# A change to a kernel

A Trainium2 kernel in raw Bass. Each change is traced through the code before it is run; then its result is given, and at the end why.

## The inputs

From the reference program:

~~~python
kernel_name = 'mk_seq_preln_d2_jaxref_r8_5be24e'
~~~

The reference program's inputs, by name, type and shape:

~~~text
L0_attn_hidden_states: float32 [4, 256, 512]
L0_attn_in_proj_w: float32 [18560, 512]
L0_attn_conv_w: float32 [10240, 1, 4]
L0_attn_conv_b: float32 [10240]
L0_attn_dt_bias: float32 [128]
L0_attn_A_log: float32 [128]
L0_attn_D: float32 [128]
L0_attn_norm_w: float32 [8192]
L0_attn_out_proj_w: float32 [512, 8192]
L0_ffn_c1_w: float32 [16, 512]
L0_ffn_c2_w: float32 [1792, 16]
L0_ffn_w1: float32 [1792, 512]
L0_ffn_w2t: float32 [1792, 512]
L1_attn_Wq_c: float32 [192, 512]
L1_attn_bq_c: float32 [192]
L1_attn_Wq_up: float32 [6144, 192]
L1_attn_bq_up: float32 [6144]
L1_attn_Wkv_c: float32 [128, 512]
L1_attn_bkv_c: float32 [128]
L1_attn_Wkv_up: float32 [8192, 64]
L1_attn_bkv_up: float32 [8192]
L1_attn_Wo: float32 [512, 128]
L1_attn_bo: float32 [512]
L1_ffn_weight: float32 [512, 512]
L1_ffn_bias: float32 [512]
L1_ffn_centroids: float32 [64, 512]
L1_ffn_assignments: int32 [512]
~~~

## The kernel

This version passes the check below. Parts that the changes do not touch are left out, as marked.

~~~python
from contextlib import ExitStack
import concourse.bass as bass
from concourse import mybir
ALU = mybir.AluOpType
ACT = mybir.ActivationFunctionType
F32 = mybir.dt.float32
BF16 = mybir.dt.bfloat16
F32R = mybir.dt.float32r
I32 = mybir.dt.int32
AX_X = mybir.AxisListType.X
P = 128
D = 512
KD = D // P
TOK = 1024
NB, SEQ = 4, 256
CH = 128
NU = TOK // CH
HALF = TOK // 2
# ... lines 19 to 25 left out
EPS = 1e-5
F1, SP1 = 1792, 32
FT1 = F1 // P
QF = F1 // 4
NF = 2 * FT1
RANK = 16
NH, QL, KVL, DN, DR, DV = 32, 192, 64, 128, 64, 128
# ... lines 33 to 38 stand in the diff
BCAT = 4
QUERY_AT = {2: (0, 2), 3: (0, 3), 4: (1, 0), 5: (1, 1), 7: (1, 2)}
QUERY_AT.update({2 * NB * i + v: (i + (v > 1), j) for i in range(1, NPAIR) for v, j in ((1, 3), (3, 0), (5, 1), (7, 2))
                 if i + (v > 1) < NPAIR})
WO_TO = ((A, C, E, T), (Y0, Y1, T, S))
class Link:
    def __init__(self, eng, sem):
        self.eng, self.sem, self.at, self.n = eng, sem, 0, 0
    def __call__(self, ins):
        self.n += 1
        ins.then_inc(self.sem, 1)
        self.eng.wait_ge(self.sem, self.at + self.n)
def bass_layers(nc, d, out):
    with ExitStack() as ctx:
# ... lines 53 to 56 left out
        PS = ctx.enter_context(nc.psum_tensor("PS", [P, 8, 512], F32))
        x = sb("x", [P, KD, TOK])
        sq = sb("sq", [P, KD, TOK])
        xnh = sb("xnh", [P, KD, TOK], F32R)
        xnl = sb("xnl", [P, KD, TOK], F32R)
# ... lines 62 to 68 left out
        identF, causal, onesD, ones = (cst[:, n * P:(n + 1) * P] for n in range(4))
# ... lines 70 to 115 left out
        r2.at = early
        dtv, dte, dtu, dtm, dtl, cum = (r2(TOK) for _ in range(6))
        logs = r2(TOK)
# ... lines 119 to 123 left out
        xn = r(KD, TOK)
        sdn = r(TOK)
        LNW = r.at
        r = Room()
        r.at = LNW
# ... lines 129 to 140 left out
        hs = r(2, HALF)
        r = Room()
        r.at = LNW
        w_qc = r(KD, QL)
        w_kvc = r(KD, P)
        projected = r.at
        bq = r(2)
        bkv = r(1)
        bv = r(NH)
        bvs = r(1)
# ... lines 151 to 158 stand in the diff
        qcB = r(TOK)
        kv = r(TOK)
        rounded_off = r.at
        osum = r(TOK)
        lasting = r.at
        kvT = r(NU, KVL)
        w_v = r(2, DV)
# ... lines 166 to 171 stand in the diff
        mxv = r(4, 2)
# ... lines 173 to 179 stand in the diff
        bd = r(KD)
        asg = r(D, dt=I32)
        iop = r(1)
        assert r.at <= projected
        r.at = chosen
        w_d = r(KD, D)
        asf = r(D)
        oneh = r(D)
        assert r.at <= rounded_off
        r.at = lasting
        lg = r(HALF)
        es = r(NU, NC)
        cmx = r(NU)
        csum = r(NU)
        hit = r(NU, NC)
        qsel = r(NU)
        diag = r(NU, P)
        csel = r(1)
        rsel = r(KD)
        qrow = r(TOK)
# ... lines 200 to 210 stand in the diff
        def query_bank(i, j):
            return C if i == 0 and j == 1 else A
        def half(h):
            return slice(h * HALF, (h + 1) * HALF)
        def col(n):
            return slice(n * P, (n + 1) * P)
        def chunk(h, c):
            return slice(h * HALF + c * P, h * HALF + (c + 1) * P)
        def in_chunks(v):
            return v.rearrange("p k (c t) -> p k c t", t=P)
        def wide_row(first, at):
            return PS[:, first:first + 4, at:at + P].unsqueeze(1).to_broadcast([P, KD, 4, P])
# ... lines 223 to 251 left out
        def _(sp):
# ... lines 253 to 258 left out
            for dst, name in ((prm, "prm"), (prm_bc, "prm_bc")):
                sp.dma_start(dst, d[name]).then_inc(s["prm_in"], 16)
            def w_load(order, block):
                sp.wait_ge(s["wlo"], order)
                sp.dma_start(w_raw, d["w_xg"][block]).then_inc(s["w_in"], 16)
            def wo_load(q):
                sp.wait_ge(s["wolo"], q)
                sp.dma_start(wo_raw, d["w_o"][q]).then_inc(s["wo_in"], 16)
# ... lines 267 to 269 left out
            sp.dma_start(wo_raw, d["w_o"][0]).then_inc(s["wo_in"], 16)
            w_load(1, 1)
            w_load(2, 2)
            sp.wait_ge(s["logs"], 1)
            sp.dma_start(decay, logs).then_inc(s["scr"], 16)
            sp.wait_ge(s["scr"], 16)
            rows(0, 0)
            rows(1, 1)
            def group(g, first=False, final=False):
                for i in range(TPG):
# ... lines 280 to 286 left out
                    sp.wait_ge(s["exps"], 3 * t + 3)
                    if t + 2 < NT:
                        rows(k, t + 2)
                    elif not k:
                        sp.dma_start(x[:, 0:2], d["x"][:, 0:2]).then_inc(s["rows0"], 16)
                    else:
                        for h in range(2):
                            sp.dma_start(x[:, 2:4, half(h)], d["x"][:, 2:4, half(h)]).then_inc(s[f"x_in{h}"], 16)
            groups(group)
            sp.wait_ge(s["c1_set"], 1)
            for n in range(4):
                sp.dma_start(c2[32 * n:32 * n + RANK], d["c2"]).then_inc(s["c2_in"], 16)
            for n in range(4):
# ... lines 300 to 327 stand in the diff
                    for dst, name in ((w_c, "w_c"), (w_d, "w_d"), (bd, "bd"), (asg[0:NC], "asg"), (iop, "iop")):
                        sp.dma_start(dst, d[name]).then_inc(s["d_in"], 16)
            for h, name in enumerate(("x4p", "x4")):
                for m in range(KD):
                    sp.wait_ge(s[name], m + 1)
                    sp.dma_start(out[:, m, half(h)], x[:, m, half(h)]).then_inc(s["out"], 16)
            sp.wait_ge(s["out"], 16 * 2 * KD)
        @block.gpsimd
        def _(po):
            freed_first(po, "pool")
            nc.gpsimd.memset(sumsq, 0.0).then_inc(s["ssz"], 1)
            po.wait_ge(s["ssz"], 1)
            po.wait_ge(s["ln_var"], 2)
            nc.gpsimd.memset(sq[:, :, :], 0.0).then_inc(s["sq_set"], 1)
            def low(order):
                po.wait_ge(s["whi"], order + 1)
                k = (order + 1) % 2
                nc.gpsimd.tensor_tensor(wl[:, k], w_raw, wh[:, k].bitcast(F32), ALU.subtract).then_inc(s["wlo"], 1)
            def from_end(t, k):
                po.wait_ge(s[f"rows{k}"], 16 * (t // 2) + 16)
                end = rowB[:, 2 * k:2 * k + 2].rearrange("p h (b t) -> p b t h", t=SEQ)[:, :, CH - 1]
                nc.gpsimd.tensor_tensor(fromend[:, k], end, aT[:, 0::2, 2 * t:2 * t + 2], ALU.subtract).then_inc(s["fromend"], 1)
            def squares(t):
                po.wait_ge(s["sqd"], t + 2)
                po.wait_ge(s["ssq"], t + 1)
                nc.gpsimd.tensor_tensor(sumsq, sumsq, ysq, ALU.add).then_inc(s["ssq"], 1)
            def z_low(t, k):
                po.wait_ge(s["zhi"], t + 1)
                nc.gpsimd.tensor_tensor(zl[:, k], zt[:, k], zh[:, k].bitcast(F32), ALU.subtract).then_inc(s["zlo"], 1)
            def wo_low(q, low=wol[:, :, :], high=woh[:, :, :]):
                po.wait_ge(s["wohi"], q + 1)
# ... lines 359 to 379 left out
            po.wait_ge(s["ln_l"], 2)
            nc.gpsimd.memset(dtm, 1.0).then_inc(s["dt_set"], 1)
            low(1)
            low(2)
            po.wait_ge(s["dt_sb"], 3)
            groups(group)
            for n in range(2 * KD):
                h, m = divmod(n, KD)
                if n == 0:
                    po.wait_ge(s["rows0"], 16 * (NT // 2) + 16)
                if m == 0:
                    po.wait_ge(s[f"x_in{h}"], 32)
                po.wait_ge(s["ol_m"], n + 1)
                nc.gpsimd.tensor_tensor(x[:, m, half(h)], x[:, m, half(h)], sq[:, m, half(h)], ALU.add).then_inc(s["x1"], 1)
            nc.gpsimd.memset(c2, 0.0)
            nc.gpsimd.memset(c1, 0.0).then_inc(s["c1_set"], 1)
            po.wait_ge(s["c2_in"], 16 * 4)
            nc.gpsimd.tensor_copy(c2r, c2).then_inc(s["c2_r"], 1)
            po.wait_ge(s["c2_r"], 1)
            R = slice(HP, P)
            nc.gpsimd.tensor_tensor(c2r[R], c2[R], c2r[R].bitcast(F32), ALU.subtract).then_inc(s["c2_r"], 1)
            for h in range(2):
                po.wait_ge(s["ln_h"], h + 3)
                nc.gpsimd.tensor_tensor(xnl[:, :, half(h)], xn[:, :, half(h)], xnh[:, :, half(h)].bitcast(F32), ALU.subtract)\
                    .then_inc(s["ln_l"], 1)
            def rest(n, part, high, low):
                k, c = n % 2, slice(part * KD * P, (part + 1) * KD * P)
                po.wait_ge(s[high], n + 1)
                nc.gpsimd.tensor_tensor(wl[:, k, c], w_f[:, k, c], wh[:, k, c].bitcast(F32), ALU.subtract)\
                    .then_inc(s[low], 1)
# ... lines 410 to 419 stand in the diff
        @block.tensor
        def _(pe):
            mm = nc.tensor.matmul
            def narrow(bank, at, ones_of, v, h):
                for k in range(v.shape[1]):
                    for c in range(4):
                        last = mm(PS[32 * c:32 * c + 32, bank, at:at + P], ones_of[:, 0:32], v[:, k, chunk(h, c)],
                                  start=(k == 0), stop=(k == v.shape[1] - 1))
                return last
            def widen(first, at, v):
                for c in range(4):
                    R = slice(32 * c, 32 * c + 1)
                    last = mm(PS[:, first + c, at:at + P], ones[R], v[R], start=True, stop=True)
                return last
            def widen_pair(j, v):
                for q in range(2):
                    c = 2 * q + j
                    R = slice(32 * c, 32 * c + 1)
# ... lines 438 to 472 left out
            def split(bank, terms):
                for n, (ah, al, bh, bl) in enumerate(terms):
                    mm(PS[:, bank], ah, bh, start=(n == 0), stop=False)
                    mm(PS[:, bank], ah, bl, start=False, stop=False)
                    last = mm(PS[:, bank], al, bh, start=False, stop=(n == len(terms) - 1))
                return last
# ... lines 479 to 687 left out
            def down(n):
                k, at = n % 2, n % FT1
# ... lines 690 to 710 left out
            for n in range(NF):
                if n + 1 < NF:
                    hidden(n + 1)
                if n == 0:
                    pe.wait_ge(s["mT"], 2 * NU)
# ... lines 716 to 718 left out
                if n == FT1 + 3:
                    pe.wait_ge(s["ln_m"], 5)
                    widen_pair(0, sdn[:, col(0)]).then_inc(s["rows_w"], 1)
                if n == FT1 + 4:
                    pe.wait_ge(s["rows_w"], 2)
                    widen_pair(1, sdn[:, col(0)]).then_inc(s["ln_mw"], 1)
# ... lines 725 to 727 left out
                if n == FT1 + 9:
                    pe.wait_ge(s["ln_rc"], 5)
                    widen_pair(0, sdn[:, col(2)]).then_inc(s["rows_w"], 1)
                if n == FT1 + 10:
                    pe.wait_ge(s["rows_w"], 3)
                    widen_pair(1, sdn[:, col(2)]).then_inc(s["ln_rw"], 1)
                down(n)
            def latent_A(h, bank):
# ... lines 736 to 742 stand in the diff
            def keys_turned():
# ... lines 744 to 770 stand in the diff
                pe.wait_ge(s["ql"], 4 * i + b // 2 * 2 + hh + 1)
                if w >= 2:
                    pe.wait_ge(s["p_e"], w - 1)
                elif w == 0:
                    pe.wait_ge(s["qc_l"], 3)
                    pe.wait_ge(s["ql"], 2)
                if w == 2 * NB // 2:
                    pe.wait_ge(s["qc_l"], 6)
                for q in range(2):
                    to, c, keys = PS[:, C + w % 2, q * SEQ:(q + 1) * SEQ], col(2 * b + q), slice(b * SEQ, (b + 1) * SEQ)
                    mm(to, qh[i % 2][:, hh, c], kvh[:, keys], start=True, stop=False)
                    mm(to, qh[i % 2][:, hh, c], kvl[:, keys], start=False, stop=False)
                    last = mm(to, ql[i % 2][:, hh, c], kvh[:, keys], start=False, stop=True)
                last.then_inc(s["s_ps"], 1)
            def turn_p(w):
                pe.wait_ge(s["p_n"], w + 1)
# ... lines 787 to 793 stand in the diff
                                                   pr[:, w % 4, q, col(kt)], identF)
                last.then_inc(s["pT_ps"], 1)
            def values(g, i, v):
# ... lines 797 to 818 stand in the diff
                    pe.wait_ge(s["x3"], KD)
                else:
                    pe.wait_ge(s["pT"], NV - 1)
# ... lines 822 to 828 stand in the diff
            mean(2, 1)
            mean_wide(2, 1)
            fold(1)
            latent_B(0, C)
            spread(2, 1)
            latent_kv(0, E)
            spread_wide(2, 1)
# ... lines 836 to 863 stand in the diff
                    pe.wait_ge(s["dn_b"], n - 1)
                project(KD + m if h else C + m % 2, w_d[:, :, col(m)], h).then_inc(s["dn_ps"], 1)
            def logits(h):
                for k in range(KD):
                    for q in range(2):
                        tokens = slice(h * HALF + q * SEQ, h * HALF + (q + 1) * SEQ)
                        last = mm(PS[q * NC:(q + 1) * NC, A, h * SEQ:(h + 1) * SEQ], w_c[:, k], xn[:, k, tokens],
# ... lines 871 to 919 left out
        def _(ac):
# ... lines 921 to 944 left out
            def high(order):
# ... lines 946 to 948 left out
            def fall_of(t, k, hh):
# ... lines 950 to 953 left out
                for u in range(NU):
                    last = act(PS[:, LB + u // 4, col(u % 4)], rowB[:, 2 * k + hh, col(u)], ACT.Relu, scale=-1.0,
                               bias=aT[:, u, 2 * t + hh:2 * t + hh + 1])
# ... lines 957 to 959 left out
            def exp_of(t, k):
                ac.wait_ge(s["fromend"], t + 1)
                ac.wait_ge(s["used"], 3 * t + 3)
                for b in range(NB):
                    for hh in range(2):
                        last = act(PS[:, LB + b // 2, col(2 * hh + b % 2)], rowB[:, 2 * k + hh, col(2 * b + 1)], ACT.Exp,
                                   bias=fromend[:, k, b, hh:hh + 1])
# ... lines 967 to 994 left out
            def group(g, first=False, final=False):
                for i in range(TPG):
# ... lines 997 to 1044 left out
                    if i in (BCAT - 1, BCAT) and not final:
                        ac.wait_ge(s["g_ps"], t + 2)
                        high(x_order(g, i + 1, final) if side == 0 else bc_order(g))
# ... lines 1048 to 1050 left out
                    if k:
                        if not (first and i < 2):
                            ac.wait_ge(s["o_ps"], 2 * t - 2)
                        z_high(t - 1, 0)
                        wo_high(PPG * g + i // 2)
            high(0)
            ac.wait_ge(s["first_in"], 16 * 2)
# ... lines 1058 to 1065 stand in the diff
            for m in range(2):
                c_bc(0, m)
            for q in range(2):
                ac.wait_ge(s["dt_T"], q + 1)
                act(dtT[:, 4 * q:4 * q + 4], PS[:, YB + q].rearrange("p (u h) -> p u h", u=4), ACT.Copy).then_inc(s["dt_sb"], 1)
            high(2)
            th_bc(0, 0)
            ac.wait_ge(s["dt_T"], 3)
            act(aT.rearrange("p (q u) h -> p q (u h)", q=2), pair_of(YB), ACT.Copy).then_inc(s["dt_sb"], 1)
# ... lines 1075 to 1086 left out
            def last_high(h):
                ac.wait_ge(s["o_ps"], 2 * NT - 4)
                ac.wait_ge(s["zd"], NT + h)
                act(zh[:, 1, half(h)], zt[:, 1, half(h)], ACT.Copy).then_inc(s["zhi"], 1)
            def last_root(h):
                ac.wait_ge(s["f0_ps"], h + 1)
                act(sd[:, col(h)], PS[:, LB + h, col(2)], ACT.Sqrt, bias=epsc, scale=1.0 / INTER0).then_inc(s["f0_sd"], 1)
            def t1_high(h, bank):
                ac.wait_ge(s["c1_ps"], h + 1)
                act(t1h[:, half(h)], PS[:, bank], ACT.Copy).then_inc(s["t1h"], 1)
# ... lines 1097 to 1115 left out
            def mask_part(v):
                u, q = divmod(v, 2)
                ac.wait_ge(s["first_ps"], v + 1)
                act(maskT[:, q * FT1 // 2:(q + 1) * FT1 // 2, col(u)],
                    PS[:, Y0:Y0 + 2].rearrange("p q (c t) -> p (q c) t", t=P)[:, 0:FT1 // 2], ACT.Relu).then_inc(s["mT"], 1)
            def rounded(n, part, done):
# ... lines 1122 to 1125 left out
                act(wh[:, k, c], w_f[:, k, c], ACT.Copy).then_inc(s["fw2h" if part else "fw1h"], 1)
            for v in range(2 * NU):
# ... lines 1128 to 1132 left out
                if v in (4, 8):
                    h = v // 4 - 1
                    ac.wait_ge(s["ln_xn"], h + 3)
                    act(xnh[:, :, half(h)], xn[:, :, half(h)], ACT.Copy).then_inc(s["ln_h"], 1)
# ... lines 1137 to 1140 left out
            for n in range(NF):
# ... lines 1142 to 1146 left out
                act(zh[:, n % 2, 0:HALF], hs[:, n % 2], ACT.Copy).then_inc(s["hs_h"], 1)
# ... lines 1148 to 1152 left out
                    square(2, 0)
                if n == FT1 + 7:
                    root(2, 0, T, 2 * P)
            def latent_A(h, bank):
                ac.wait_ge(s["qc_ps"], 3 * h + 1)
                act(qcA[:, half(h)], PS[:, bank], ACT.Identity, bias=bq[:, 0:1]).then_inc(s["qc"], 1)
# ... lines 1159 to 1170 stand in the diff
                ac.wait_ge(s["qc"], 3 * h + 3)
                act(kvh[:, half(h)], kv[:, half(h)], ACT.Copy).then_inc(s["qc_h"], 1)
# ... lines 1173 to 1186 stand in the diff
                    ac.wait_ge(s["pT_ps"], w - 3)
                for q in range(2):
                    last = act(pr[:, w % 4, q], PS[:, C + w % 2, q * SEQ:(q + 1) * SEQ], ACT.Exp,
                               bias=nmx[:, w % 4, q:q + 1], scale=float(DN + DR) ** -0.5,
                               accum_out=rs[:, w % 4, q:q + 1])
                last.then_inc(s["p_e"], 1)
            def copy(w):
                ac.wait_ge(s["pT_ps"], w + 1)
                if w >= 4:
                    ac.wait_ge(s["pv_ps"], w // 2 - 1)
                act(pT[:, w % 4], PS[:, T + w % 2].rearrange("p (a b) -> p a b", a=2), ACT.Copy).then_inc(s["pT"], 1)
# ... lines 1198 to 1207 stand in the diff
            fold(1)
            square(2, 1)
            latent_B(0, C)
            root(2, 1, Y0)
# ... lines 1212 to 1237 stand in the diff
            def dense(m):
                ac.wait_ge(s["dn_ps"], m + 1)
                act(dn[:, m, half(0)], PS[:, C + m % 2], ACT.Identity, bias=bd[:, m:m + 1]).then_inc(s["dn_b"], 1)
            act(sdn[:, HALF:HALF + 1], epsc, ACT.Sqrt)
            mean(3, 0, A)
            square(3, 0)
            root(3, 0, A)
            mean(3, 1, Y0)
# ... lines 1246 to 1257 left out
        def _(ve):
            V = nc.vector
            freed_first(ve, "dve")
            tt, ts, stt = V.tensor_tensor, V.tensor_scalar, V.scalar_tensor_tensor
# ... lines 1262 to 1268 left out
            def inverse(n, h, sd=sdn):
                ve.wait_ge(s["ln_sd"], 2 * n + h + 1)
                V.reciprocal(sd[:, col(2 + h)], sd[:, col(2 + h)]).then_inc(s["ln_rc"], 1)
# ... lines 1272 to 1283 left out
            V.memset(ones, 1.0).then_inc(s["dt_set"], 1)
# ... lines 1285 to 1289 left out
            V.tensor_copy(wh[:, 0, w0], w_dt).then_inc(s["dt_set"], 1)
            ve.wait_ge(s["dt_set"], 2)
            tt(wl[:, 0, w0], w_dt, wh[:, 0, w0].bitcast(F32), ALU.subtract).then_inc(s["dt_set"], 1)
# ... lines 1293 to 1298 left out
            ts(prm[:, :, 0:5], prm[:, :, 0:5], 0.5, None, ALU.mult)
            ts(prm[:, :, 6:7], prm[:, :, 6:7], 0.5, None, ALU.mult)
            ts(prm_bc[:, :, 0:5], prm_bc[:, :, 0:5], 0.5, None, ALU.mult).then_inc(s["prm"], 1)
            ve.wait_ge(s["dt_A"], 1)
            less = hv[:, 3:4]
            link(ts(less, hv[:, 2:3], -1.0, None, ALU.mult))
            for h in range(2):
                ve.wait_ge(s["dt_ps"], h + 1)
                ts(dtv[:, half(h)], PS[:, LB + h], hv[:, 0:1], None, ALU.add).then_inc(s["dt_v"], 1)
# ... lines 1308 to 1318 stand in the diff
            for u in range(NU):
                last = V.tensor_tensor_scan(cum[:, col(u)], dtm[:, col(u)], dtv[:, col(u)], 0.0, ALU.mult, ALU.add)
            link(last)
            ts(logs, cum, less, None, ALU.mult).then_inc(s["logs"], 1)
            def quarters(v):
                return v.rearrange("p (q b t) -> p q b t", q=2, t=SEQ)
            def tap(a, bank, w, k, done, order):
# ... lines 1326 to 1328 left out
                ins = stt(o, pair_of(bank).rearrange("p q (b t) -> p q b t", t=SEQ)[:, :, :, :SEQ - k], w[:, 3 - k:4 - k], o,
                          ALU.mult, ALU.add)
                ins.then_inc(s["tap"] if k < 3 else done, 1)
            def gate(n, k):
                ve.wait_ge(s["th_g"], n + 1)
                stt(both(sg[:, k]), both(sg[:, k]), 1.0, pair_of(GB if n else YB), ALU.add, ALU.mult).then_inc(s["sgd"], 1)
            def silu_x(n, k):
                ve.wait_ge(s["th_x"], n + 1)
                stt(xs[:, k], thx, 1.0, xs[:, k], ALU.add, ALU.mult).then_inc(s["xs"], 1)
# ... lines 1338 to 1341 left out
            def silu_bc(g, m):
                ve.wait_ge(s["th_bc"], 2 * g + m + 1)
                stt((Bs, Cs)[m], (thx if g == 0 and m == 0 else thc), 1.0, (Bs, Cs)[m], ALU.add, ALU.mult).then_inc(s["bcs"], 1)
            def turned(t):
                ve.wait_ge(s["T_ps"], t + 1)
                tt(xdt.rearrange("p u (h c) -> p u h c", h=2), pair_of(YB).rearrange("p q (u h c) -> p (q u) h c", u=4, h=2),
                   across(dtT[:, :, bass.ds(2 * t, 2)].unsqueeze(3), (P, NU, 2, HP)), ALU.mult).then_inc(s["xdt"], 1)
            def weigh(t, hh):
                ve.wait_ge(s["exps"], 3 * t + hh + 1)
                by = GT[:, t // TPG % 2]
                if hh < 2:
                    tt(both(ring[:, hh]), pair_of(LB), both(by[:, 0:TOK]), ALU.mult).then_inc(s["used"], 1)
# ... lines 1354 to 1450 left out
            def last_sum(n):
# ... lines 1452 to 1459 left out
                tt(o, o, PS[:, LB:LB + 4, col(h)], ALU.mult).then_inc(s["ol_m"], 1)
            def t1_sum(h, bank):
# ... lines 1462 to 1464 left out
                stt(t1[:, half(h)], t1h[:, half(h)].bitcast(F32), low_rows, PS[:, bank], ALU.mult, ALU.add).then_inc(s["t1"], 1)
# ... lines 1466 to 1478 left out
            for b in range(4):
                R = slice(32 * b, 32 * b + SP1)
# ... lines 1481 to 1487 left out
            for v in range(2 * NU):
# ... lines 1489 to 1492 left out
                if v == 3:
                    t1_sum(1, Y0)
                ve.wait_ge(s["in_ps"], v + 1)
                scores = PS[:, 2 * q:2 * q + 2, 0:QF].rearrange("p b (g i) -> p b g i", i=SP1)
                top = mx[:, q].rearrange("p (b g) -> p b g", b=2)
                V.tensor_reduce(top, scores, AX_X, ALU.max).then_inc(s["mx"], 1)
                ve.wait_ge(s["mx"], v + 1)
                if v >= 2:
# ... lines 1501 to 1508 stand in the diff
                if n >= 2:
                    ve.wait_ge(s["hs_l"], n - 1)
                stt(hs[:, k], PS[:, A + k], 0.0, maskT[:, n % FT1, half(h)], ALU.max, ALU.mult).then_inc(s["hs"], 1)
                ve.wait_ge(s["hs_h"], n + 1)
                tt(zl[:, k, 0:HALF], hs[:, k], zh[:, k, 0:HALF].bitcast(F32), ALU.subtract).then_inc(s["hs_l"], 1)
                if n % FT1 == FT1 - 1:
                    ve.wait_ge(s["f_out"], n + 1)
                    tt(x[:, :, half(h)], x[:, :, half(h)], PS[:, C:C + KD], ALU.add).then_inc(s["x2"], 1)
                if n == FT1 + 4:
                    ve.wait_ge(s["ln_mw"], 5)
                    tt(in_pairs(xn[:, :, half(0)]), in_pairs(x[:, :, half(0)]), paired_row(), ALU.subtract).then_inc(s["ln_xc"], 1)
                if n == FT1 + 8:
                    inverse(2, 0)
                if n == FT1 + 11:
                    ve.wait_ge(s["ln_rw"], 5)
# ... lines 1524 to 1538 stand in the diff
                ts(nmx[:, w % 4], mxv[:, w % 4], -float(DN + DR) ** -0.5, None, ALU.mult).then_inc(s["nmx"], 1)
            def norm(w):
                ve.wait_ge(s["p_e"], w + 1)
                la(V.reciprocal(rinv[:, w % 4], rs[:, w % 4]))
                tt(pr[:, w % 4], pr[:, w % 4], across(rinv[:, w % 4].unsqueeze(2), (P, 2, SEQ)), ALU.mult)\
                    .then_inc(s["p_n"], 1)
            link(V.reduce_sum(bvs, bv, AX_X))
            latent_low(0, 0)
            center(2, 1)
            latent_low(1, 0)
            inverse(2, 1)
            scaled(2, 1)
# ... lines 1551 to 1561 stand in the diff
                    latent_low(1, 1)
                    latent_low(2, 1)
                if w - 1 in QUERY_AT:
                    query(*QUERY_AT[w - 1])
            def value_sum(h):
                ve.wait_ge(s["wv_ps"], 2 * NPAIR - 1 + h)
                ts(osum[:, half(h)], PS[:, Y0 + h], bvs, None, ALU.add).then_inc(s["bvs"], 1)
            def residual(h):
                for m in range(KD):
                    ve.wait_ge(s["wo_ps"], KD * h + m + 1)
                    o = x[:, m, half(h)]
                    stt(o, PS[:, WO_TO[h][m]], bo[:, m:m + 1], o, ALU.add, ALU.add).then_inc(s["x3"], 1)
# ... lines 1574 to 1576 left out
            ts(oneh[0:NC], asf[0:NC], iop[0:NC], None, ALU.is_equal).then_inc(s["csel"], 1)
# ... lines 1578 to 1589 left out
            tt(es, logits, across(cmx.unsqueeze(2), (P, NU, NC)), ALU.subtract).then_inc(s["ct_mx"], 1)
# ... lines 1591 to 1598 left out
            ts(csel[0:NC], PS[0:NC, A, 0:1], 0.0, None, ALU.is_gt).then_inc(s["csel"], 1)
# ... lines 1600 to 1613 left out
def layout(np, v):
# ... lines 1615 to 1648 left out
    L["w_qc"] = ptile(f("L1_attn_Wq_c").T)
    L["w_kvc"] = ptile(f("L1_attn_Wkv_c").T)
    bq = np.zeros((P, 2), np.float32)
# ... lines 1652 to 1671 left out
def kernel(**inputs):
# ... lines 1673 to 1679 left out
    d["scr"] = nc.dram_tensor("scr", [3, H0, TOK], BF16).ap()
# ... lines 1681 to 1685 left out
~~~

## The check

Each version is built for the chip and then run in the instruction-level simulator with its race detector on. The run must end, and the outputs must be finite and agree with the reference within bounds. A version can fail by a data race, a semaphore race, a deadlock, NaN or inf, wrong values, a read of memory that it has not written, or a refusal by the build. The simulator fills memory that was never written with NaN and refuses most reads of bytes that still belong to an earlier tile. The race detector takes semaphore waits and drains, with what follows from them, as order. Queue order serves between TensorE's matmuls and transposes, except in the row-tile case below; on another engine it does not order a compute instruction's write after an earlier compute instruction's read, whatever the distance. It also counts as data races, when nothing orders them, two engines on one PSUM bank and 32-partition quadrant, reads included; two matmuls from different row tiles of one tiling mode into one bank and quadrant; and two Pool instructions in which different Q7 cores both read or both write the same 16 partitions, the cores being counted from each operand's start partition. A wait on an engine's compute instruction covers its earlier compute instructions. Most reads of SBUF or PSUM bytes last written under another tensor's name are refused, padding included.

## Change 1, to the kernel above

~~~diff
--- before.py
+++ after.py
@@ -33,6 +33,7 @@
 NPAIR = NH // 2
 NV = 2 * NB * NPAIR
 QROWS = QL - P + 1
+QB = QL - P
 NC = 64
 A, B, C, E, Y0, Y1, T, S = range(8)
 XB, GB, LB, YB = 0, 2, 4, 6
@@ -151,8 +152,11 @@
         bo = r(KD)
         w_oT = r(D)
         HW = QL + 1 + KVL
-        w_h = r(2, 2, HW)
+        w_h = r(2, 2, HW + QB)
         lAB = r(2, 4, P)
+        biasT = r(NH)
+        bqB = r(2)
+        bias_rows = sdn[0:NH, HALF + KVL:HALF + 2 * KVL]
         assert r.at <= chosen
         r.at = chosen
         qcA = r(TOK)
@@ -166,6 +170,8 @@
         qcAh, qcBh, kvh = (xnh[:, n] for n in range(3))
         qcAl, qcBl, kvl = (xnl[:, n] for n in range(3))
         lABh, lABl = (v.rearrange("p a (n c) -> p a n c", n=4) for v in (woh, wol))
+        wvh, wvl = lABl[:, :, 1], lABl[:, :, 3]
+        oTh, oTl = xnh[:, 3], xnl[:, 3]
         qh, ql = (zh, wh), (zl, wl)
         pr = r(4, 2, SEQ)
         nmx = r(4, 2)
@@ -173,7 +179,6 @@
         rs = r(4, 2)
         rinv = r(4, 2)
         pT = r(4, 2, SEQ)
-        oT = r(2, TOK)
         r = Room()
         r.at = LNW
         w_c = r(KD, NC)
@@ -200,11 +205,11 @@
         dn = r(KD, TOK)
         s = {n: sem("s_" + n) for n in (
             "cst_in x_in0 x_in1 first_in prm_in x1 ln_h ln_l w_in whi wlo wo_in wohi wolo zhi zlo x2 x3 x4 x4p ln_mean ln_m ln_mw ln_rc ln_rw ln_xc ln_sq ln_var ln_sd ln_xn link "
-            "dt_ps dt_v dt_set dt_abs dt_e dt_u dt_ln dt_A dt_dt dt_T logs scr rows0 rows1 sq_set "
+            "dt_ps dt_v dt_set dt_abs dt_e dt_A dt_dt dt_T logs scr rows0 rows1 sq_set "
             "bc_ps x_ps g_ps T_ps fromend Y_ps G_ps o_ps c_x c_bc th_x th_bc th_g fall exps "
             "sqd ssz ssq conv_x conv_bc xs bcs sgd xdt used yv zd z_last gtm oacc prm f0_ps f0_sd f0_rc rows_w ol_ps ol_x ol_m tap dt_sb "
             "f_in c2_in c1_set c2_r c1_ps t1h t1 in_ps mx eq eqT_ps eqT first_ps mT w_f0 w_f1 h_ps hs hs_h hs_l fw1h fw1l fw2h fw2l f_out "
-            "a_in qc_ps qc kvT_ps kvT qc_h qc_l w_h0 w_h1 w_v0 w_v1 lab cb_ps cb cb_h cb_l q_ps qp ql s_ps nmx p_e p_n pT_ps pT pv_ps oT wv_ps bvs wo_ps "
+            "a_in qc_ps qc qc_h qc_l w_h0 w_h1 w_v0 w_v1 qb qb_ps cb_ps cb cb_h cb_l q_ps qp ql s_ps nmx p_e p_n pT_ps pT pv_ps oT oT_l wvh wvl wv_ps bvs wo_ps "
             "d_in ct_ps ct_sb ct_t ct_mx ct_e hit cnt_ps csel rs_ps qs_ps dn_ps dn_b dn_m out".split())}
         def fold_step(i):
             return 2 if i else 4
@@ -300,28 +305,34 @@
                 sp.dma_start(c1[:, :, 32 * n:32 * n + RANK], d["c1"]).then_inc(s["f_in"], 16)
             def heads_load(i):
                 k = i % 2
-                sp.dma_start(w_h[:, k], d["w_h"][i][:, :, 0:HW]).then_inc(s[f"w_h{k}"], 16)
+                sp.dma_start(w_h[:, k, :, 0:QL], d["w_h"][i][:, :, 0:QL]).then_inc(s[f"w_h{k}"], 16)
+                sp.dma_start(w_h[:, k, :, QL:], d["w_h"][i][:, :, P:HW]).then_inc(s[f"w_h{k}"], 16)
                 sp.dma_start(lAB[:, k, 0::2, KVL:], d["w_h"][i][:, :, HW:]).then_inc(s[f"w_h{k}"], 16)
-                sp.dma_start(lAB[0:QROWS, k, 1::2, KVL:], d["w_hB"][i]).then_inc(s[f"w_h{k}"], 16)
+                for n in range(2):
+                    sp.dma_start(lAB[n * QB:(n + 1) * QB, k, 1::2, KVL:], d["w_hB"][i][0:QB]).then_inc(s[f"w_h{k}"], 16)
             for n in range(NF):
                 if n >= 2:
                     sp.wait_ge(s["fw2l"], n - 1)
                 sp.dma_start(w_f[:, n % 2], d["w_f"][n % FT1]).then_inc(s[f"w_f{n % 2}"], 16)
                 if n == 5:
-                    sp.wait_ge(s["lab"], 1)
+                    sp.wait_ge(s["mT"], 2 * NU)
                     for dst, name in ((w_qc, "w_qc"), (w_kvc, "w_kvc"), (bq, "bq"), (bkv, "bkv"), (bv, "bv"), (bo, "bo"), (w_oT, "w_oT")):
                         sp.dma_start(dst, d[name]).then_inc(s["a_in"], 16)
+                    for n in range(2):
+                        sp.dma_start(bqB[n * QB:(n + 1) * QB], d["bq"][0:QB]).then_inc(s["a_in"], 16)
+                        sp.dma_start(bias_rows[n * NPAIR:(n + 1) * NPAIR], d["w_hB"][:, QB, n]).then_inc(s["a_in"], 16)
                 if n in (6, 7):
                     heads_load(n - 6)
             sp.wait_ge(s["x2"], 2)
             for i in range(NPAIR + 1):
                 k = i % 2
                 if 2 <= i < NPAIR:
-                    sp.wait_ge(s["cb_l"], i - 1)
+                    sp.wait_ge(s["cb_l"], 2 * i - 2)
+                    sp.wait_ge(s["qb"], i - 1)
                     heads_load(i)
                 if i:
                     if i > 2:
-                        sp.wait_ge(s["wv_ps"], 2 * i - 4)
+                        sp.wait_ge(s["wvl"], i - 2)
                     sp.dma_start(w_v[:, 1 - k], d["w_v"][i - 1]).then_inc(s[f"w_v{1 - k}"], 16)
                 if i == 2:
                     sp.wait_ge(s["qc_l"], 6)
@@ -410,10 +421,25 @@
             for n in range(NF):
                 rest(n, 0, "fw1h", "fw1l")
                 rest(n, 1, "fw2h", "fw2l")
+            def values_low(i):
+                k = i % 2
+                po.wait_ge(s["wvh"], i + 1)
+                nc.gpsimd.tensor_tensor(wvl[:, k], w_v[:, k], wvh[:, k].bitcast(F32), ALU.subtract).then_inc(s["wvl"], 1)
             for i in range(NPAIR):
                 po.wait_ge(s["cb_h"], i + 1)
-                nc.gpsimd.tensor_tensor(lABl[:, i % 2], lAB[:, i % 2], lABh[:, i % 2].bitcast(F32), ALU.subtract)\
+                if i:
+                    po.wait_ge(s["cb_l"], 2 * i)
+                if i >= 2:
+                    values_low(i - 2)
+                k, R = i % 2, slice(QB, P)
+                nc.gpsimd.tensor_tensor(lABl[:, k, 0::2], lAB[:, k, 0::2], lABh[:, k, 0::2].bitcast(F32), ALU.subtract)\
                     .then_inc(s["cb_l"], 1)
+                po.wait_ge(s["cb_l"], 2 * i + 1)
+                nc.gpsimd.tensor_tensor(lABh[R, k, 1::2], lAB[R, k, 1::2], lABh[R, k, 1::2].bitcast(F32), ALU.subtract)\
+                    .then_inc(s["cb_l"], 1)
+            po.wait_ge(s["cb_l"], 2 * NPAIR)
+            for i in range(NPAIR - 2, NPAIR):
+                values_low(i)
             for m in range(KD):
                 po.wait_ge(s["dn_m"], m + 1)
                 nc.gpsimd.tensor_tensor(x[:, m, half(0)], x[:, m, half(0)], dn[:, m, half(0)], ALU.add).then_inc(s["x4p"], 1)
@@ -736,7 +762,8 @@
                 project(bank, w_qc[:, :, 0:P], h).then_inc(s["qc_ps"], 1)
             def latent_B(h, bank):
                 for k in range(KD):
-                    last = mm(PS[0:QL - P, bank], w_qc[:, k, P:QL], xn[:, k, half(h)], start=(k == 0), stop=(k == KD - 1))
+                    for n in range(2):
+                        last = mm(PS[n * QB:(n + 1) * QB, bank], w_qc[:, k, P:QL], xn[:, k, half(h)], start=(k == 0), stop=(k == KD - 1))
                 last.then_inc(s["qc_ps"], 1)
             def latent_kv(h, bank):
                 project(bank, w_kvc, h).then_inc(s["qc_ps"], 1)
@@ -744,27 +771,42 @@
                 pe.wait_ge(s["qc"], 6)
                 for u in range(NU):
                     last = nc.tensor.transpose(PS[:, S, u * KVL:(u + 1) * KVL], kv[0:KVL, col(u)], identF[0:KVL, 0:KVL])
-                last.then_inc(s["kvT_ps"], 1)
+                last.then_inc(s["qc_ps"], 1)
             def fold(i):
                 if i:
                     pe.wait_ge(s["cb"], i)
-                pe.wait_ge(s[f"w_h{i % 2}"], 48 * (i // 2) + 48)
+                    pe.wait_ge(s["qb"], i)
+                pe.wait_ge(s[f"w_h{i % 2}"], 80 * (i // 2) + 80)
                 w = w_h[:, i % 2]
                 for n in range(4):
-                    last = mm(PS[:, B, SEQ + n * KVL:SEQ + (n + 1) * KVL], w[:, n // 2, col(n % 2)], w[:, n // 2, QL + 1:HW],
+                    last = mm(PS[:, B, SEQ + n * KVL:SEQ + (n + 1) * KVL], w[:, n // 2, col(n % 2)], w[:, n // 2, 2 * P + 1:],
                               start=True, stop=True)
+                if i < 2:
+                    fold_bias(i, 0)
+                if i == 0:
+                    pe.wait_ge(s["a_in"], 16 * 11)
+                    mm(PS[KVL:, B, KVL:KVL + NH], bias_rows, identF[0:NH, 0:NH], start=True, stop=True).then_inc(s["qb_ps"], 1)
                 last.then_inc(s["cb_ps"], 1)
+            def fold_bias(i, at):
+                w = w_h[:, i % 2]
+                for hh in range(2):
+                    last = mm(PS[0:KVL, B, at + hh:at + hh + 1], w[:, hh, 2 * P + 1:], w[:, hh, 2 * P:2 * P + 1], start=True, stop=True)
+                last.then_inc(s["qb_ps"], 1)
             def query(i, j):
                 h, hh = divmod(j, 2)
-                pe.wait_ge(s["cb_l"], i + 1)
+                pe.wait_ge(s["cb_l"], 2 * i + 2)
                 if i or j > 1:
                     pe.wait_ge(s["ql"], 4 * i + j)
-                R = slice(0, QROWS)
+                R = slice(0, QB)
                 a, b, k = 2 * hh, 2 * hh + 1, i % 2
+                to = PS[:, query_bank(i, j)]
                 if i == 0:
                     pe.wait_ge(s["qc_l"], 3 * h + 2)
-                split(query_bank(i, j), [(lABh[:, k, a], lABl[:, k, a], qcAh[:, half(h)], qcAl[:, half(h)]),
-                          (lABh[R, k, b], lABl[R, k, b], qcBh[R, half(h)], qcBl[R, half(h)])]).then_inc(s["q_ps"], 1)
+                mm(to, lABh[:, k, a], qcAh[:, half(h)], start=True, stop=False)
+                mm(to, lABh[:, k, a], qcAl[:, half(h)], start=False, stop=False)
+                mm(to, lABl[:, k, a], qcAh[:, half(h)], start=False, stop=False)
+                mm(to, lABh[:, k, b], qcBh[:, half(h)], start=False, stop=False)
+                mm(to, lABh[R, k, b], qcBl[R, half(h)], start=False, stop=True).then_inc(s["q_ps"], 1)
             def scores(w):
                 i, v = divmod(w, 2 * NB)
                 b, hh = divmod(v, 2)
@@ -787,7 +829,7 @@
                 if w >= 2:
                     pe.wait_ge(s["pT"], w - 1)
                 elif w == 1:
-                    pe.wait_ge(s["kvT"], 1)
+                    pe.wait_ge(s["qc"], 7)
                 for kt in range(2):
                     for q in range(2):
                         last = nc.tensor.transpose(PS[:, T + w % 2, kt * SEQ + q * P:kt * SEQ + (q + 1) * P],
@@ -797,22 +839,28 @@
                 b = g % NB
                 if g:
                     pe.wait_ge(s["oT"], g)
+                    pe.wait_ge(s["oT_l"], g)
                 if v == fold_step(i) and i + 2 < NPAIR:
                     fold(i + 2)
+                elif v == fold_step(i) + 2 and i + 2 < NPAIR:
+                    pe.wait_ge(s["cb"], i + 3)
+                    fold_bias(i + 2, SEQ)
                 else:
                     pe.wait_ge(s["cb"], min(i + 3, NPAIR) if v > 2 else min(i + 2, NPAIR))
                 pe.wait_ge(s["pT"], 2 * g + 2)
-                pe.wait_ge(s["kvT"], 1)
+                pe.wait_ge(s["qc"], 7)
                 for kt in range(2):
                     for hh in range(2):
                         last = mm(PS[hh * KVL:(hh + 1) * KVL, B, 0:SEQ], kvT[:, 2 * b + kt], pT[:, (2 * g + hh) % 4, kt],
                                   start=(kt == 0), stop=(kt == 1))
                 last.then_inc(s["pv_ps"], 1)
             def sum_up(i, h):
-                pe.wait_ge(s[f"w_v{i % 2}"], 16 * (i // 2) + 16)
-                pe.wait_ge(s["oT"], NB * i + 2 * h + 2)
-                mm(PS[:, Y0 + h], w_v[:, i % 2], oT[:, i % 2, half(h)], start=(i == 0), stop=(i == NPAIR - 1))\
-                    .then_inc(s["wv_ps"], 1)
+                k = i % 2
+                pe.wait_ge(s["wvl"], i + 1)
+                pe.wait_ge(s["oT_l"], NB * i + 2 * h + 2)
+                mm(PS[:, Y0 + h], wvh[:, k], oTh[:, half(h)], start=(i == 0), stop=False)
+                mm(PS[:, Y0 + h], wvl[:, k], oTh[:, half(h)], start=False, stop=False)
+                mm(PS[:, Y0 + h], wvh[:, k], oTl[:, half(h)], start=False, stop=(i == NPAIR - 1)).then_inc(s["wv_ps"], 1)
             def project_out(h):
                 pe.wait_ge(s["bvs"], h + 1)
                 if h:
@@ -822,7 +870,7 @@
                 for m in range(KD):
                     mm(PS[:, WO_TO[h][m]], w_oT[:, col(m)], osum[:, half(h)], start=True, stop=True).then_inc(s["wo_ps"], 1)
             fold(0)
-            pe.wait_ge(s["a_in"], 16 * 7)
+            pe.wait_ge(s["a_in"], 16 * 11)
             pe.wait_ge(s["ln_xn"], 5)
             latent_A(0, A)
             pe.wait_ge(s["x2"], 2)
@@ -836,28 +884,32 @@
             pe.wait_ge(s["qc"], 2)
             query(0, 0)
             query(0, 1)
-            for w in range(NV + 5):
+            for w in range(0, NV + 6, 2):
                 i, v = divmod(w, 2 * NB)
                 if w < NV:
                     scores(w)
                 if w == 0:
                     pe.wait_ge(s["ln_xn"], 6)
                     latent_A(1, Y0)
-                if w == 1:
+                if w < NV:
+                    scores(w + 1)
+                if w == 0:
                     latent_B(1, Y1)
                     latent_kv(1, S)
                 if w == 2:
                     keys_turned()
-                if 2 <= w < NV + 2:
-                    turn_p(w - 2)
-                if w % 2 == 0 and 4 <= w < NV + 4:
+                if 4 <= w < NV + 4:
                     values(w // 2 - 2, i, v)
                 if w == NV + 2:
                     project_out(0)
                 if v in (0, 4) and w >= 2 * NB:
                     sum_up(i - 1, v // 4)
-                if w in QUERY_AT:
-                    query(*QUERY_AT[w])
+                for u in (w, w + 1):
+                    if 2 <= u < NV + 2:
+                        turn_p(u - 2)
+                for u in (w, w + 1):
+                    if u in QUERY_AT:
+                        query(*QUERY_AT[u])
             def dense(m, h):
                 n = KD * h + m
                 if n in (2, 3):
@@ -1058,8 +1110,8 @@
             act(hv[:, 2:3], hv[:, 1:2], ACT.Exp).then_inc(s["dt_A"], 1)
             ac.wait_ge(s["dt_abs"], 1)
             act(dte, dte, ACT.Exp).then_inc(s["dt_e"], 1)
-            ac.wait_ge(s["dt_u"], 1)
-            act(dtl, dtu, ACT.Ln).then_inc(s["dt_ln"], 1)
+            ac.wait_ge(s["dt_abs"], 2)
+            act(dtl, dtu, ACT.Ln).then_inc(s["dt_e"], 1)
             act(hv[:, 4:5], hv[:, 1:2], ACT.Tanh)
             high(1)
             ac.wait_ge(s["prm"], 1)
@@ -1159,12 +1211,10 @@
                 ac.wait_ge(s["qc"], 3 * h + 1)
                 act(qcAh[:, half(h)], qcA[:, half(h)], ACT.Copy).then_inc(s["qc_h"], 1)
             def latent_B(h, bank):
-                R = slice(0, QROWS)
                 ac.wait_ge(s["qc_ps"], 3 * h + 2)
-                act(qcB[0:QL - P, half(h)], PS[0:QL - P, bank], ACT.Identity, bias=bq[0:QL - P, 1:2]).then_inc(s["qc"], 1)
+                act(qcB[:, half(h)], PS[:, bank], ACT.Identity, bias=bqB[:, 1:2]).then_inc(s["qc"], 1)
                 ac.wait_ge(s["qc"], 3 * h + 2)
-                ac.wait_ge(s["lab"], 2)
-                act(qcBh[R, half(h)], qcB[R, half(h)], ACT.Copy).then_inc(s["qc_h"], 1)
+                act(qcBh[:, half(h)], qcB[:, half(h)], ACT.Copy).then_inc(s["qc_h"], 1)
             def latent_kv(h, bank):
                 ac.wait_ge(s["qc_ps"], 3 * h + 3)
                 act(kv[:, half(h)], PS[:, bank], ACT.Identity, bias=bkv).then_inc(s["qc"], 1)
@@ -1173,14 +1223,31 @@
             def fold(i):
                 k = i % 2
                 ac.wait_ge(s["cb_ps"], i + 1)
+                if i < 2:
+                    ac.wait_ge(s["qb_ps"], i + 2)
                 act(lAB[:, k, :, 0:KVL], PS[:, B, SEQ:].rearrange("p (n c) -> p n c", n=4), ACT.Copy).then_inc(s["cb"], 1)
                 ac.wait_ge(s["cb"], i + 1)
-                ac.wait_ge(s[f"w_h{k}"], 48 * (i // 2) + 48)
+                ac.wait_ge(s[f"w_h{k}"], 80 * (i // 2) + 80)
                 act(lABh[:, k], lAB[:, k], ACT.Copy).then_inc(s["cb_h"], 1)
+                if i < 2:
+                    fold_bias(i, 0)
+            def fold_bias(i, at):
+                ac.wait_ge(s["qb_ps"], i + 2)
+                if i == 0:
+                    act(biasT[KVL:], PS[KVL:, B, KVL:KVL + NH], ACT.Copy)
+                act(biasT[0:KVL, i::NPAIR], PS[0:KVL, B, at:at + 2], ACT.Copy).then_inc(s["qb"], 1)
+            def values_high(i):
+                k = i % 2
+                ac.wait_ge(s[f"w_v{k}"], 16 * (i // 2) + 16)
+                if i >= 2:
+                    ac.wait_ge(s["wv_ps"], 2 * i - 2)
+                act(wvh[:, k], w_v[:, k], ACT.Copy).then_inc(s["wvh"], 1)
             def query(i, j):
                 h, hh = divmod(j, 2)
                 ac.wait_ge(s["q_ps"], 4 * i + j + 1)
-                act(qh[i % 2][:, hh, half(h)], PS[:, query_bank(i, j)], ACT.Copy).then_inc(s["qp"], 1)
+                ac.wait_ge(s["qb"], i + 1)
+                act(qh[i % 2][:, hh, half(h)], PS[:, query_bank(i, j)], ACT.Identity, bias=biasT[:, hh * NPAIR + i:hh * NPAIR + i + 1])\
+                    .then_inc(s["qp"], 1)
             def exp(w):
                 ac.wait_ge(s["nmx"], w + 1)
                 if w >= 4:
@@ -1198,10 +1265,10 @@
             def value(g):
                 i, b = divmod(g, NB)
                 ac.wait_ge(s["pv_ps"], g + 1)
-                if i >= 2:
-                    ac.wait_ge(s["wv_ps"], 2 * i - 4 + b // 2 + 1)
-                act(oT[:, i % 2, b * SEQ:(b + 1) * SEQ], PS[:, B, 0:SEQ], ACT.Copy).then_inc(s["oT"], 1)
-            ac.wait_ge(s["a_in"], 16 * 7)
+                if i:
+                    ac.wait_ge(s["wv_ps"], 2 * i - 2 + b // 2 + 1)
+                act(oTh[:, b * SEQ:(b + 1) * SEQ], PS[:, B, 0:SEQ], ACT.Copy).then_inc(s["oT"], 1)
+            ac.wait_ge(s["a_in"], 16 * 11)
             fold(0)
             latent_A(0, A)
             mean(2, 1, Y0)
@@ -1212,26 +1279,37 @@
             latent_kv(0, E)
             query(0, 0)
             query(0, 1)
-            for w in range(NV + 5):
+            for w in range(0, NV + 6, 2):
                 i, v = divmod(w, 2 * NB)
-                if 2 <= w < NV + 2:
-                    copy(w - 2)
                 if w < NV:
                     exp(w)
                 if w == 0:
                     latent_A(1, Y0)
-                if w == 1:
+                if w == 2:
+                    ac.wait_ge(s["qc_ps"], 7)
+                    act(kvT, PS[:, S].rearrange("p (u c) -> p u c", u=NU), ACT.Copy).then_inc(s["qc"], 1)
+                if 4 <= w < NV + 4:
+                    ac.wait_ge(s["pv_ps"], w // 2 - 1)
+                if v == fold_step(i) and i + 2 < NPAIR:
+                    fold(i + 2)
+                elif v == fold_step(i) + 2 and i + 2 < NPAIR:
+                    fold_bias(i + 2, SEQ)
+                if 4 <= w < NV + 4:
+                    value(w // 2 - 2)
+                if v == 6 and i < NPAIR:
+                    values_high(i)
+                if 2 <= w < NV + 2:
+                    copy(w - 2)
+                if w < NV:
+                    exp(w + 1)
+                if w == 0:
                     latent_B(1, Y1)
                     latent_kv(1, S)
-                if w == 2:
-                    ac.wait_ge(s["kvT_ps"], 1)
-                    act(kvT, PS[:, S].rearrange("p (u c) -> p u c", u=NU), ACT.Copy).then_inc(s["kvT"], 1)
-                if w % 2 == 0 and 4 <= w < NV + 4:
-                    value(w // 2 - 2)
-                if w in QUERY_AT:
-                    query(*QUERY_AT[w])
-                if v == fold_step(i) and i + 2 < NPAIR:
-                    fold(i + 2)
+                if 2 <= w < NV + 2:
+                    copy(w - 1)
+                for u in (w, w + 1):
+                    if u in QUERY_AT:
+                        query(*QUERY_AT[u])
             def logits(h):
                 ac.wait_ge(s["ct_ps"], h + 1)
                 act(lg[:, h * SEQ:(h + 1) * SEQ], PS[:, A, h * SEQ:(h + 1) * SEQ], ACT.Copy).then_inc(s["ct_sb"], 1)
@@ -1308,11 +1386,11 @@
             ve.wait_ge(s["dt_v"], 2)
             stt(dte, dtv, -1.0, dtv, ALU.mult, ALU.min).then_inc(s["dt_abs"], 1)
             ve.wait_ge(s["dt_e"], 1)
-            ts(dtu, dte, 1.0, None, ALU.add).then_inc(s["dt_u"], 1)
-            ve.wait_ge(s["dt_u"], 1)
+            ts(dtu, dte, 1.0, None, ALU.add).then_inc(s["dt_abs"], 1)
+            ve.wait_ge(s["dt_abs"], 2)
             link(stt(cum, dtu, -1.0, dte, ALU.add, ALU.subtract))
             link(stt(dtv, dtv, 0.0, cum, ALU.max, ALU.subtract))
-            ve.wait_ge(s["dt_ln"], 1)
+            ve.wait_ge(s["dt_e"], 2)
             tt(dtv, dtv, dtl, ALU.add).then_inc(s["dt_dt"], 1)
             ve.wait_ge(s["dt_dt"], 1)
             ve.wait_ge(s["dt_set"], 4)
@@ -1501,8 +1579,6 @@
                     ve.wait_ge(s["eqT_ps"], v - 1)
                 tt(eq[:, q].rearrange("p (b g i) -> p b g i", b=2, i=SP1), scores, across(top.unsqueeze(3), shape),
                    ALU.is_equal).then_inc(s["eq"], 1)
-            ve.wait_ge(s["mT"], 2 * NU)
-            V.memset(lAB, 0.0).then_inc(s["lab"], 1)
             for n in range(NF):
                 k, h = n % 2, n // FT1
                 ve.wait_ge(s["h_ps"], n + 1)
@@ -1524,15 +1600,22 @@
                     tt(in_pairs(xn[:, :, half(0)]), in_pairs(xn[:, :, half(0)]), paired_row(), ALU.mult).then_inc(s["ln_xn"], 1)
             ve.wait_ge(s["x2"], 2)
             def latent_low(n, h):
-                dst, src, high = ((qcAl, qcA, qcAh), (qcBl[0:QROWS], qcB[0:QROWS], qcBh[0:QROWS]), (kvl, kv, kvh))[n]
+                dst, src, high = ((qcAl, qcA, qcAh), (qcBl[0:QB], qcB[0:QB], qcBh[0:QB]), (kvl, kv, kvh))[n]
                 ve.wait_ge(s["qc_h"], 3 * h + n + 1)
                 tt(dst[:, half(h)], src[:, half(h)], high[:, half(h)].bitcast(F32), ALU.subtract).then_inc(s["qc_l"], 1)
-            V.memset(qcB[QL - P:QROWS], 1.0).then_inc(s["lab"], 1)
             la = link
             def query(i, j):
                 h, hh = divmod(j, 2)
                 ve.wait_ge(s["qp"], 4 * i + j + 1)
-                tt(ql[i % 2][:, hh, half(h)], PS[:, query_bank(i, j)], qh[i % 2][:, hh, half(h)].bitcast(F32), ALU.subtract).then_inc(s["ql"], 1)
+                stt(ql[i % 2][:, hh, half(h)], PS[:, query_bank(i, j)], biasT[:, hh * NPAIR + i:hh * NPAIR + i + 1],
+                    qh[i % 2][:, hh, half(h)].bitcast(F32), ALU.add, ALU.subtract).then_inc(s["ql"], 1)
+            def value_low(g):
+                i, b = divmod(g, NB)
+                to = slice(b * SEQ, (b + 1) * SEQ)
+                ve.wait_ge(s["oT"], g + 1)
+                if i:
+                    ve.wait_ge(s["wv_ps"], 2 * i - 2 + b // 2 + 1)
+                tt(oTl[:, to], PS[:, B, 0:SEQ], oTh[:, to].bitcast(F32), ALU.subtract).then_inc(s["oT_l"], 1)
             def top(w):
                 ve.wait_ge(s["s_ps"], w + 1)
                 la(V.tensor_reduce(mxv[:, w % 4], PS[:, C + w % 2].rearrange("p (q t) -> p q t", q=2), AX_X, ALU.max))
@@ -1551,11 +1634,13 @@
             latent_low(2, 0)
             query(0, 0)
             query(0, 1)
-            for w in range(NV + 1):
+            for w in range(NV + 5):
                 if w < NV:
                     top(w)
-                if w:
+                if 0 < w <= NV:
                     norm(w - 1)
+                if w >= 5 and w % 2:
+                    value_low((w - 5) // 2)
                 if w == 1:
                     latent_low(0, 1)
                 if w == 2:
~~~

### Trace

1. Hunks in order.
- `QB = 64`; `w_h` grows to 321 columns; new `biasT`, `bqB`, `bias_rows` (a view of `sdn`, columns 576..639).
- `wvh`, `wvl` alias `lABl[:, :, 1]` and `[:, :, 3]`; `oTh`, `oTl` alias `xnh[:, 3]`, `xnl[:, 3]`; `oT` is dropped.
- Semaphores: `dt_u dt_ln lab kvT_ps kvT` go; `qb qb_ps oT_l wvh wvl` come.
- SP: five DMAs per `heads_load`, eleven on `a_in`, new waits.
- Pool: `values_low`; two `cb_l` increments per pair.
- PE: `latent_B` on both halves, `fold`, `fold_bias`, five-matmul `query`, three-matmul `sum_up`, loop in steps of 2.
- ACT and DVE: merged dt semaphores, `fold_bias`, `values_high`, biased `query`, `value_low`, both `lab` memsets removed.

2. Counts. `heads_load` has 1+1+1+2 = 5 DMAs, so 80 per load, matching `80 * (i // 2) + 80`. `a_in` gets 7+2·2 = 11 DMAs, matching `16 * 11`. Semaphores: five out, five in. `dt_abs` has DVE increments only and `dt_e` ACT increments only, each second increment behind a wait. The kvT copy is the seventh `qc` increment after six latents, and `keys_turned` the seventh `qc_ps`. All agree.

3. Shapes. The second DMA copies source columns 128..256 (129) into 192..320 (129). Column 256 holds source 192, the bias column; 257.. hold source 193..256, the 64 key columns. `col(1)` now holds source 128..191 twice, so slots 1 and 3 of `lAB` carry duplicated rows, as do `qcB` and `bqB`. Pool turns `lABh[64:128, k, 1::2]` into the low part. The fourth query matmul gives high·high plus low·high, the fifth high·low on 64 rows: the three terms of `split`. `biasT` column `hh * 16 + i` matches `bias_rows[n * 16 + i]`.

4. With the `lAB` memset gone, is any byte read unwritten? Columns 0..63 come from the ACT copy on all partitions; columns 64.. of slots 0, 2 from the third DMA, of slots 1, 3 from the two half DMAs. All are covered. The removed `mT` wait moves to SP at n = 5, ahead of `heads_load(0)`. `bias_rows` lands in `sdn` columns 576..639; the printed users of `sdn` touch `col(0)` to `col(3)` and column 512, the last written by ACT after the whole loop. No overlap.

5. Two increments on one matmul? In PE `fold`, `last.then_inc(s["cb_ps"], 1)` names the fourth fold matmul, since `fold_bias` has its own local `last`; each matmul carries one increment. For i = 0, `qb_ps` goes 1 (bias), 2 (identity matmul); fold(1) gives 3. ACT waits `qb_ps >= i + 2`: 2, then 3; `fold_bias(2, SEQ)` gives 4 and ACT waits 4. Consistent. The identity matmul contracts over 32 rows into partitions 64..127, the bias matmuls write partitions 0..63 and are adjacent in another quadrant pair; all start at row 0, so no second row tile appears.

6. Bank B, ACT against PE. PE fold(1) waits `cb >= 1` and `qb >= 1`, covering both ACT reads of fold(0). First `values`, w = 4, i = 0: v = 4 = `fold_step(0)`, PE fold(2) waits `cb >= 2`, `qb >= 2`. It then writes the value matmuls. ACT at w = 4 waits `pv_ps >= 1` before `fold(2)` reads `PS[:, B, SEQ:]`, so PE has finished. At w = 6, g = 1: PE waits `oT >= 1`, `oT_l >= 1`, `cb >= 3`, then `fold_bias(2, SEQ)` and the values. ACT waits `pv_ps >= 2`, reads bias, then `value(1)`. The next PE write waits `oT >= 2`, and the Trainium skill, "PSUM — Partial Sum Buffer", states that ScalarE's queue is strict FIFO; by the check's rule a wait on `oT` covers ACT's earlier bias read. Closed.

7. Bank B, DVE against ACT. `value_low(g)` reads `PS[:, B, 0:SEQ]` after `oT >= g + 1`. ACT's next bank B read lies behind `pv_ps >= g + 2`, which PE gives only after `oT_l >= g + 1`. At w = 10: ACT waits `pv_ps >= 4`, PE `values(3)` waited `oT_l >= 3`; ACT runs fold(3), then `value(3)`, then DVE. Ordered in every trip.

8. `oTh`/`oTl`, single-buffered. `value(4)` (i = 1, b = 0) waits `wv_ps >= 1`; `sum_up(0, 0)` at w = 8 waits `oT_l >= 2`, `wvl >= 1`. `value(6)` waits `wv_ps >= 2`, from `sum_up(0, 1)` at w = 12, which waits `oT_l >= 4`. DVE `value_low(3)` stands at its w = 11 after `top(11)`, `norm(10)`; PE issued `scores(11)` at w = 10. At PE w = 12, `values(4)` waits `oT_l >= 4`, supplied likewise; `values(g)` at w = 2g+4 needs `value_low(g-1)` at DVE w = 2g+3, whose scores came one trip earlier. Last: `value_low(63)` at w = 131 < NV+5 = 133. No cycle. The last earlier readers of `xnh[:, 3]` are the hidden matmuls, completed before `pv_ps`.

9. Pool chain. `values_low(0)` stands at Pool i = 2, after `cb_h >= 3` (ACT w = 4) and waits `wvh >= 1` (ACT w = 6). Does ACT reach w = 6 without Pool? It needs `pv_ps >= 2` and queries (0,·), (1,0), (1,1), needing `cb_l >= 4`, given at i = 1. Yes. `cb_l` 6 follows, needed by query (2,0) at u = 11. `values_low(1)` at i = 3 waits for ACT w = 14, so `cb_l` 8 comes after it; query (3,0) stands at u = 19. `sum_up(1, 0)` at w = 16 finds `wvl >= 2`. SP loads heads(4) after `cb_l >= 6`, `qb >= 3`; fold(4) at w = 18; heads(5) after `cb_l >= 8`, fold(5) at w = 26. `w_v[1]` issues after `heads_load(2)`, early. `w_v[2]` waits `wvl >= 1`, after `heads_load(3)` (`cb_l >= 4`). No deadlock.

10. Overwrites of `lABh[:, k]` by ACT fold(i+2): the last reader is query (i, 3) at u = 8i+1, issued on PE before fold(i+2) at w = 8i+2, whose `cb_ps` ACT waits on. Pool's in-place write of pair i is covered by SP's `cb_l >= 2i+2` before the load that ACT waits on. `wvh[:, k]` rewrite waits `wv_ps >= 2i-2`, and `w_v` landing follows `wvl >= i-1`, covering Pool's read. First write of `wvh` into `wol`: earlier users finished long before through `x2`. The SP overwrite of `w_h` waits `qb >= i-1`, covering `fold_bias(i-2)`.

11. PE reorder. `turn_p(1)` writes S after `qc >= 7`; ACT's kvT copy precedes `copy(0)` at w = 2 and needs `keys_turned`, issued before `turn_p`. `scores(w+1)` waits `p_e >= w`, from the previous trip's `exp(w-1)`. `exp(4)` waits `pT_ps >= 1`, from PE w = 2. Queries (0,2) and (0,3) share bank A: (0,3) waits `ql >= 3`; DVE issues query (0,2) at w = 3 after `top(3)`, and `scores(3)` precedes. `scores(4)` needs `ql >= 3`. `scores(8)` needs `ql >= 5`, DVE w = 5, ahead of `value_low(0)` or beside it, after `top(5)`. Query (1,3) at u = 9 gives `ql` 8 at DVE w = 10, after `top(10)`; `scores(12)` needs 7 and `scores(13)` needs 8. Satisfied. `project_out(0)` at w = 130 follows `sum_up(15, 0)` at 128.

12. Legality. The DVE `stt` has one PSUM tensor input; pointer scalar and SBUF input start at partition 0. Pool's operands all start at 64; its `wvl` wait for repeated `wvh` reads uses the same cores. The room definitions behind `assert r.at <= chosen` are left out; growth is 256+32+2 floats.

13. No fault follows from the printed lines. The riskiest new access is DVE's read of bank B in `value_low`, closed by `pe.wait_ge(s["oT_l"], g)` with ACT's `pv_ps` wait. The version should pass; a residual race is the likeliest failure.

Verdict before the run: it passes the check (chance of passing: 66 in 100).

### Result

The version passed the check. It also gave the right result on a Trainium2 chip.

## Why change 1 passed

A near version failed with a data race:

~~~text
PsumBankConflict: PSUM bank conflict (core 0): DVE READ(PS) and the earlier Activation READ(PS) both use PSUM bank 1, partitions 0-31, and nothing orders them: the earlier instruction is Activation instruction #2311 and engine DVE is only synchronized with Activation instructions through #2310.
Prior Instruction I-18085 : ACT Activation wait:S[s_cb_ps]>=3 out=[dt.float32@arena_set+8236:[[25960, 128], [128, 4], [1, 64]]] in=[dt.float32@PS_set+768:[[4096, 128], [1, 256]], 0, 1, 0] func=ActivationFunctionType.Copy  update:S[s_cb]++1
[cut]
~~~

From that version to this one:

~~~diff
--- before.py
+++ after.py
@@ -1290,9 +1290,11 @@
                     act(kvT, PS[:, S].rearrange("p (u c) -> p u c", u=NU), ACT.Copy).then_inc(s["qc"], 1)
                 if 4 <= w < NV + 4:
-                    value(w // 2 - 2)
+                    ac.wait_ge(s["pv_ps"], w // 2 - 1)
                 if v == fold_step(i) and i + 2 < NPAIR:
                     fold(i + 2)
                 elif v == fold_step(i) + 2 and i + 2 < NPAIR:
                     fold_bias(i + 2, SEQ)
+                if 4 <= w < NV + 4:
+                    value(w // 2 - 2)
                 if v == 6 and i < NPAIR:
                     values_high(i)
~~~

The weak place is PSUM bank B, which gains a new reader: DVE's `value_low` reads `PS[:, B, 0:SEQ]`. The deciding rule stands in the check and in the Trainium skill, "PSUM — Partial Sum Buffer": two engines on one bank and quadrant collide, read against read and on disjoint columns too.

The wait that ties `value_low(g)` to ACT is `ve.wait_ge(s["oT"], g + 1)`. It covers the copy in `value(g)` and ACT's earlier instructions. This version places `value(w // 2 - 2)` after `fold(i + 2)` and `fold_bias(i + 2, SEQ)`, so `oT` covers their bank B reads.

The near version ran `value` first. Its message names an ACT copy that waits `cb_ps >= 3`, reads at offset 768 (bank 1, column 256) and increments `cb`: `fold(2)`, at w = 4. DVE is synchronized through #2310 and the copy is #2311. The DVE read is likely `value_low(0)`, released by `value(0)` one instruction too early. The kernel before the change also ran `value` ahead of `fold`, but `value_low` did not exist there.

Moving `value` down took its `pv_ps` wait along; `ac.wait_ge(s["pv_ps"], w // 2 - 1)` restores it, keeping the fold read behind PE's value matmuls. ACT's next trip stays behind DVE through `pe.wait_ge(s["oT_l"], g)`. Removing either wait: not run.

The trace in hindsight. Step 7 decided it: "fold(3), then `value(3)`, then DVE". Step 13 named the right access but closed it without that order, the thing the near version lacked.

Step 6, "both ACT reads of fold(0)": there are three, the `lAB` copy and two `biasT` copies; `qb` is on the last, so the wait covers them all. Step 10, "u = 8i+1 … w = 8i+2": for i = 0 these are 3 and 4; the order holds. Step 11, "ahead of `value_low(0)`": DVE issues the query after it at w = 5. Step 12, "operands all start at 64": only the second subtract; the first and `values_low` start at 0. "its `wvl` wait": Pool waits on `wvh`, `cb_h` and `cb_l`.

Steps 8 and 10 (earlier users of `xnh[:, 3]`, `wol`) and 12 (space) rested on left-out lines; the pass settles them for the check.

To carry over. When a change adds a second engine as reader of a PSUM bank, list every access of the first engine to that bank and quadrant in the same trip, disjoint columns included, and check that the increment the new reader waits on comes after each of them that does not itself stay behind the new reader by a wait. When a block is moved to get that order, check which waits it carried for the instructions that now precede it.
